# A change to a kernel

A Trainium2 kernel in raw Bass. Each change is traced through the code before it is run; then its result is given, and at the end why.

## The inputs

From the reference program:

~~~python
kernel_name = 'mk_conv_seq_d2_conv_nchw512_2d7994'
~~~

The reference program's inputs, by name, type and shape:

~~~text
x: float32 [8, 512, 32, 32]
L0_conv_gn_w: float32 [512]
L0_conv_gn_b: float32 [512]
L0_conv_qkv_w: float32 [1536, 512]
L0_conv_out_w: float32 [512, 512]
L0_conv_out_b: float32 [512]
L1_conv_gn_scale: float32 [512]
L1_conv_gn_bias: float32 [512]
L1_conv_wq: float32 [512, 512]
L1_conv_bq: float32 [512]
L1_conv_wk: float32 [512, 512]
L1_conv_bk: float32 [512]
L1_conv_wv: float32 [512, 512]
L1_conv_bv: float32 [512]
L1_conv_wp: float32 [512, 512]
L1_conv_bp: float32 [512]
~~~

## The kernel

This version passes the check below. Parts that the changes do not touch are left out, as marked.

~~~python
from contextlib import ExitStack
import concourse.bass as bass
from concourse import mybir
ALU = mybir.AluOpType
ACT = mybir.ActivationFunctionType
F32 = mybir.dt.float32
F32R = mybir.dt.float32r
AX_X = mybir.AxisListType.X
P = 128
B, C, N = 8, 512, 1024
KT = C // P
JT = N // P
HEADS, HD = 8, 64
PAIRS = HEADS // 2
QU = 256
TILES = QU // P
UNITS = N // QU
HALF = 512
TURNS = JT // 2
PROBS = 4
SCALE = float(C) ** -0.5
EPS0, EPS1 = 1e-5, 1e-6
GROUPS = 32
V_GNW, V_GNB, V_OB, V_GS, V_GB, V_BQ, V_BK, V_BV, V_BP = range(9)
W_QK, W_V, W_O, W_Q1, W_K1, W_P1, W_V1 = 0, 8, 12, 16, 20, 24, 28
S_QK, S_V, S_O, S_Q1, S_K1, S_M1 = 0, 8, 12, 16, 20, 24
CHUNKS = 28
def f(ap):
    return ap.bitcast(F32)
def wait(eng, sem, value):
    if isinstance(value, int) and value <= 0:
        return
    eng.wait_ge(sem, value)
# ... lines 34 to 36 left out
class Slots:
# ... lines 38 to 46 left out
        self.per_full, self.per_act, self.per_dve = len(w.items), w.act[-1], w.dve[-1]
# ... lines 48 to 50 left out
        for it in items:
            counts.append(counts[-1] + (it[0] in kinds))
        return counts
    def slot(self, it):
        return self.pos[it] % 2
    def full(self, b, it):
        return b * self.per_full + (len(self.pre) + self.pos[it] + 1)
    def act_done(self, b, it):
        return b * self.per_act + (self.pre_act[-1] + self.act[self.pos[it] + 1])
    def dve_done(self, b, it):
        return b * self.per_dve + (self.pre_dve[-1] + self.dve[self.pos[it] + 1])
    def act_before(self, b):
        return b * self.per_act + self.pre_act[-1]
    def dve_before(self, b):
        return b * self.per_dve + self.pre_dve[-1]
    def wait_free(self, eng, act_released, dve_released, b, it):
        n = self.pos[it] - 2
        if n < 0 and isinstance(b, int) and b == 0:
            kind = self.pre[n][0]
            n += len(self.pre)
            act, dve = self.pre_act[n + 1], self.pre_dve[n + 1]
        else:
            kind = self.items[n][0]
            back = 0 if n >= 0 else len(self.items)
            act = self.pre_act[-1] + self.act[n + back + 1] - (self.act[-1] if back else 0)
            dve = self.pre_dve[-1] + self.dve[n + back + 1] - (self.dve[-1] if back else 0)
        if kind in self.act_kinds:
            wait(eng, act_released, b * self.per_act + act)
        if kind in self.dve_kinds:
            wait(eng, dve_released, b * self.per_dve + dve)
# ... lines 81 to 85 left out
def split_weights(nc, w_in, scratch, vecs, b2):
    with ExitStack() as ctx:
        def sb(name, shape, dt=F32):
            return ctx.enter_context(nc.sbuf_tensor(name, shape, dt))
        def sem(name):
            return ctx.enter_context(nc.semaphore(name))
# ... lines 92 to 94 left out
        both = sb("w_split", [P, 2, 4, 2, HALF], F32R)
# ... lines 96 to 99 left out
        pair_in, hi_done, lo_done = sem("w_pair_in"), sem("w_hi"), sem("w_lo")
# ... lines 101 to 106 left out
        def _(sp):
            for g in range(groups):
                if g < groups - 1:
                    if g >= 2:
                        sp.wait_ge(lo_done, g - 1)
# ... lines 112 to 115 left out
                if g >= 1:
                    sp.wait_ge(lo_done, g)
                    sp.dma_start(scratch[:, 4 * g - 4:4 * g], f(both[:, (g - 1) % 2])).then_inc(stored[(g - 1) % 2], 16)
            sp.wait_ge(lo_done, groups)
# ... lines 120 to 123 left out
        def _(act):
            for g in range(groups):
# ... lines 126 to 131 left out
                nc.scalar.activation(both[:, g % 2, :, 0, :], source(g), ACT.Copy).then_inc(hi_done, 1)
        @block.vector
        def _(dve):
            for g in range(groups):
                dve.wait_ge(hi_done, g + 1)
                nc.vector.tensor_tensor(both[:, g % 2, :, 1, :], source(g), f(both[:, g % 2, :, 0, :]),
                                        ALU.subtract).then_inc(lo_done, 1)
            dve.wait_ge(bias_done, 1)
            nc.vector.tensor_tensor(b2[:], bias[:, 0:KT], vecs[:, V_BP, :], ALU.add).then_inc(b2_done, 1)
# ... lines 141 to 154 left out
class Norm:
    CHAIN = 6
    def __init__(self, nc, tag, sb, sem, eps, weight, shift, averager, minus_half):
# ... lines 158 to 169 left out
        self.halves = sem(f"{tag}_halves")
# ... lines 171 to 176 left out
        self.lo_done = sem(f"{tag}_lo_done")
    def tile_stats(self, dve, n, ct, x):
        v = self.nc.vector
        for k in range(2):
            v.bn_stats(self.stats[:, ct, k, :], x[:, k * HALF:(k + 1) * HALF]).then_inc(self.halves, 1)
        wait_apart(dve, self.halves, n * (2 * KT) + (2 * ct + 2), self.passed)
# ... lines 183 to 186 left out
    def after_means(self, dve, n, psum, released, released_count):
# ... lines 188 to 195 left out
        v.tensor_tensor(self.var[:], self.var[:], self.mv[:, :, 1], ALU.add).then_inc(self.chain, 1)
# ... lines 197 to 199 left out
    def after_vars(self, psum, released):
        self.nc.vector.tensor_scalar(self.vareps[:], psum, self.eps, None, ALU.add).then_inc(released, 1)
# ... lines 202 to 213 left out
    def tile_hi(self, act, n, ct, x, out):
        act.wait_ge(self.chain, n * self.CHAIN + 6)
        self.nc.scalar.activation(out, x, ACT.Identity, bias=self.b[:, ct:ct + 1],
                                  scale=self.a[:, ct:ct + 1]).then_inc(self.hi_done, 1)
# ... lines 218 to 222 left out
    def tile_lo(self, pool, n, ct, x, hi, out):
        pool.wait_ge(self.mid_done, n * KT + (ct + 1))
        self.nc.gpsimd.tensor_tensor(out, x, f(hi), ALU.subtract).then_inc(self.lo_done, 1)
# ... lines 226 to 229 left out
def attend_heads(nc, x, x1, scratch, vecs, tables):
    with ExitStack() as ctx:
        def sb(name, shape, dt=F32):
            return ctx.enter_context(nc.sbuf_tensor(name, shape, dt))
        def sem(name):
            return ctx.enter_context(nc.semaphore(name))
        U = HEADS * UNITS
        TILES_KEPT = 6
        LAG = 2
        BEHIND = 3
        ident = tables[:, 0:P]
        norm = Norm(nc, "gn0", sb, sem, EPS0, vecs[:, V_GNW, :], vecs[:, V_GNB, :], tables[:, P:2 * P],
# ... lines 242 to 247 left out
        q_st = sb("q_st", [P, 2, N], F32R)
        k_hi = sb("k_hi", [P, 2, N], F32R)
        k_lo = sb("k_lo", [P, 2, N], F32R)
        probs = sb("probs", [P, TILES_KEPT, N])
        pt_hi = sb("pt_hi", [P, TURNS, 2, QU], F32R)
        pt_lo = sb("pt_lo", [P, TURNS, 2, QU], F32R)
# ... lines 254 to 257 left out
        x_in = sb("x_in", [P, 2, N])
        neg_max = sb("neg_max", [P, TILES_KEPT])
        total = sb("total", [P, TILES_KEPT])
        inverse = sb("inverse", [P, TILES_KEPT])
        slot = ctx.enter_context(nc.psum_tensor("slot", [P, 2, 2 * HALF], F32))
        turn = ctx.enter_context(nc.psum_tensor("turn", [P, 2, 2, QU], F32))
        mix = ctx.enter_context(nc.psum_tensor("mix", [P, 2, HALF], F32))
        x_loaded = [sem("x_loaded0"), sem("x_loaded1")]
# ... lines 266 to 277 stand in the diff
        turn_full = sem("turn_full")
        turn_hi = sem("turn_hi")
        turn_lo = sem("turn_lo")
        mixed = sem("mixed")
        side_ready = sem("side_ready")
        mix_added = sem("mix_added")
        pair_hi = sem("pair_hi")
        pair_lo = sem("pair_lo")
        STATS_AT, MEANS_AT, VARS_AT, COEF_AT, NORM_AT = 1, 6, 8, 9, 27
        def projected_at(s):
            if s >= U:
                return HEADS, s - U
            if s % 2 == 0 and s // UNITS + 1 < HEADS:
                return s // UNITS + 1, (s % UNITS) // 2
            return None
        def order(last):
            items = []
            for s in range(U):
                items.append(("S", s, 0))
                if projected_at(s):
                    items.append(("QK",) + projected_at(s))
                items.append(("S", s, 1))
                if s < LAG:
                    items += [("V", 2 * s), ("V", 2 * s + 1)]
                if not last and s in (MEANS_AT, VARS_AT):
                    items.append(("GN", s))
            if not last:
                items += [("QK", HEADS, 0), ("QK", HEADS, 1)]
            return items + [("OUT", m) for m in range(KT)]
        pre = [("GN", "means"), ("GN", "vars"), ("QK", 0, 0), ("QK", 0, 1)]
# ... lines 308 to 316 stand in the diff
            def load_x(b, i):
                sp.dma_start(x_in[:, i % 2], x[b, i * P:(i + 1) * P, :]).then_inc(x_loaded[i % 2], 16)
            def load_qk(h):
                sp.dma_start(f(w_qk[:, h % 2].rearrange("p a k m -> p (a k m)")),
                             scratch[:, S_QK + h % HEADS].rearrange("p a n -> p (a n)")).then_inc(qk_loaded[h % 2], 16)
            def load_vo(c, chunk, loaded):
                sp.dma_start(f(w_vo[:, c]), scratch[:, chunk + c]).then_inc(loaded[c], 16)
            for i in range(KT):
                if i >= 2:
                    sp.wait_ge(norm.tiles, i - 1)
                load_x(0, i)
            for c in range(2):
                load_qk(c)
            for i in range(2):
                sp.wait_ge(norm.tiles, KT - 1 + i)
                load_x(0, i)
            for c in range(4):
                load_vo(c, S_V, v_loaded)
            for i in range(2, KT):
                sp.wait_ge(norm.lo_done, i - 1)
                load_x(0, i)
            def body(b, last):
# ... lines 339 to 349 stand in the diff
                    sp.wait_ge(slot_full, b * ring.per_full + (ring.full(0, ("QK", HEADS, 1)) - ring.per_full))
# ... lines 351 to 360 stand in the diff
                    load_vo(c, S_O, o_loaded)
                if not last:
                    for i in range(2, KT):
                        sp.wait_ge(norm.tiles, b * KT + (KT + i - 1))
                        load_x(b + 1, i)
                sp.wait_ge(slot_full, r.full(b, ("QK", 1, 1)))
                load_qk(3)
                if not last:
                    for i in range(2):
                        sp.wait_ge(norm.tiles, b * KT + (2 * KT - 1 + i))
                        load_x(b + 1, i)
                for h in range(4, HEADS if last else HEADS + 2):
                    sp.wait_ge(slot_full, r.full(b, ("QK", h - 2, 1)))
                    load_qk(h)
                if not last:
                    for i in range(2, KT):
# ... lines 377 to 394 stand in the diff
        @block.tensor
        def _(pe):
            def project_qk(r, b, h, half, kts):
                item = ("QK", h, half)
                cols = slice(half * HALF, (half + 1) * HALF)
                at = r.slot(item) if h else half
                for kt in kts:
                    if kt == 0 and half == 0:
                        pe.wait_ge(qk_loaded[h % 2], b * (8 * HEADS) + 16 * (h // 2 + 1))
                    if kt == 0 and h == 0:
                        pe.wait_ge(dve_released, half + 1)
                    if kt == 0 and h:
                        r.wait_free(pe, act_released, dve_released, b, item)
                    if h % HEADS == 0 and half == 0:
                        pe.wait_ge(norm.lo_done, (b + (h // HEADS)) * KT + (kt + 1))
                    mm = three(nc, slot[:, at, 0:HALF], w_qk[:, h % 2, 0, kt], w_qk[:, h % 2, 1, kt],
                               n_hi[:, kt, cols], n_lo[:, kt, cols], kt == 0, kt == KT - 1)
                if kt == KT - 1:
                    mm.then_inc(slot_full, 1)
            norm.mean_matmul(pe, 0, slot[:, 0, 0:KT]).then_inc(slot_full, 1)
            norm.var_matmul(pe, 0, slot[:, 1, 0:KT]).then_inc(slot_full, 1)
            pe.wait_ge(zeroed, 1)
            for half in range(2):
                project_qk(ring, 0, 0, half, range(KT))
            def body(b, last):
                r = ring_last if last else ring
                def project_v(i):
                    r.wait_free(pe, act_released, dve_released, b, ("V", i))
                    for kt in range(KT):
                        if i == 0:
                            pe.wait_ge(v_loaded[kt], b * 16 + 16)
                        for jj in range(2):
                            js = slice((2 * i + jj) * P, (2 * i + jj + 1) * P)
                            mm = three(nc, slot[:, r.slot(("V", i)), jj * HALF:(jj + 1) * HALF],
# ... lines 429 to 453 stand in the diff
                    wait(pe, turn_lo, b * (TURNS * U) + (TURNS * u + a - 1))
                    for jj in range(2):
                        for t in range(TILES):
                            mm = nc.tensor.transpose(turn[:, a % 2, jj, t * P:(t + 1) * P],
                                                     probs[:, (TILES * u + t) % TILES_KEPT,
                                                           (2 * a + jj) * P:(2 * a + jj + 1) * P], ident)
                    mm.then_inc(turn_full, 1)
                def mix_item(k):
                    u, a = k // TURNS, k % TURNS
                    pe.wait_ge(turn_lo, b * (TURNS * U) + (k + 1))
                    if k == 0:
                        pe.wait_ge(dve_released, r.dve_done(b, ("V", JT // 2 - 1)))
                    if a == 0:
                        wait(pe, mix_added, b * U + (u - 1))
                    for n, part in enumerate((pt_hi, pt_lo)):
                        for jj in range(2):
                            mm = nc.tensor.matmul(mix[:, u % 2, 0:QU], vt[:, 2 * a + jj, u // UNITS, :], part[:, a, jj, :],
                                                  start=(n == 0 and a + jj == 0),
                                                  stop=(n == 1 and a == TURNS - 1 and jj == 1))
                    mm.then_inc(mixed, 1)
                def project_out(m, pairs):
                    if 0 in pairs:
                        r.wait_free(pe, act_released, dve_released, b, ("OUT", m))
                        pe.wait_ge(o_loaded[m], b * 16 + 16)
                    w = w_vo[:, m].rearrange("p a (k m) -> p a k m", k=KT)
                    for kt in pairs:
                        if m == 0:
                            pe.wait_ge(pair_lo, b * PAIRS + (kt + 1))
                        for half in range(2):
                            cols = slice(half * HALF, (half + 1) * HALF)
                            mm = three(nc, slot[:, r.slot(("OUT", m)), cols], w[:, 0, kt], w[:, 1, kt],
                                       o_hi[:, kt, cols], o_lo[:, kt, cols], kt == 0, kt == PAIRS - 1)
                    if PAIRS - 1 in pairs:
                        mm.then_inc(slot_full, 1)
                def group_stats(s, product):
                    r.wait_free(pe, act_released, dve_released, b, ("GN", s))
                    product(pe, b + 1, slot[:, r.slot(("GN", s)), 0:KT]).then_inc(slot_full, 1)
                for s in range(U + LAG):
                    part = projected_at(s)
                    for a in range(TURNS):
                        if s >= LAG:
                            turn_item(s - LAG, a)
                            k = TURNS * (s - LAG) + a - BEHIND
                            if k >= 0:
                                mix_item(k)
# ... lines 499 to 509 stand in the diff
                        project_v(2 * s + 1)
                    if not last and s == MEANS_AT:
                        group_stats(s, norm.mean_matmul)
                    if not last and s == VARS_AT:
                        group_stats(s, norm.var_matmul)
                for k in range(TURNS * U - BEHIND, TURNS * U):
                    mix_item(k)
# ... lines 517 to 520 left out
                for m in range(2, KT):
                    project_out(m, range(PAIRS))
            over_batches(pe, body)
        @block.scalar
        def _(act):
            for ct in range(KT):
                act.wait_ge(x_loaded[ct % 2], 16 * (2 + ct // 2 + 1))
                norm.tile_hi(act, 0, ct, x_in[:, ct % 2], n_hi[:, ct])
# ... lines 529 to 539 stand in the diff
                r = ring_last if last else ring
                def v_hi(i):
                    act.wait_ge(slot_full, r.full(b, ("V", i)))
                    for jj in range(2):
                        src = slot[:, r.slot(("V", i)), jj * HALF:(jj + 1) * HALF].rearrange("p (g e d) -> p g e d", g=PAIRS, e=2)
                        dst = vt[:, 2 * i + jj].rearrange("p (g e) (w d) -> p g (e w) d", e=2, w=2)[:, :, 0:4:3]
                        done = nc.scalar.activation(dst, src, ACT.Copy)
                    done.then_inc(act_released, 1)
                def exponentials(u, t):
# ... lines 549 to 557 stand in the diff
                    act.wait_ge(turn_full, b * (TURNS * U) + (TURNS * u + a + 1))
                    wait(act, mixed, b * (TURNS * U) + (TURNS * (u - 1) + a + 1))
                    nc.scalar.activation(pt_hi[:, a], turn[:, a % 2], ACT.Copy).then_inc(turn_hi, 1)
                def sides(u):
                    odd = (u // UNITS) % 2
                    to, frm = (slice(HD, P), slice(0, HD)) if odd else (slice(0, HD), slice(HD, P))
                    act.wait_ge(mixed, b * (TURNS * U) + TURNS * (u + 1))
                    wait(act, mix_added, b * U + (u - 1))
                    nc.scalar.activation(side[to, u % 2, :], mix[frm, u % 2, 0:QU], ACT.Copy).then_inc(side_ready, 1)
                def pair_his(u):
                    g = u // (2 * UNITS)
                    act.wait_ge(mix_added, b * U + (u + 1))
                    nc.scalar.activation(o_hi[:, g, :], o_mid[:, g % 2], ACT.Copy).then_inc(pair_hi, 1)
                for s in range(U + LAG + 2):
                    turned = LAG <= s < U + LAG
                    part = projected_at(s) if s < U + (0 if last else LAG) else None
                    if turned:
                        turn_his(s - LAG, 0)
                    if LAG < s <= U:
                        exponentials(s - 1, 1)
                    if turned:
                        turn_his(s - LAG, 1)
                    if s < U and part:
# ... lines 581 to 586 stand in the diff
                        qk_hi(r, b, *part)
                    if turned:
                        turn_his(s - LAG, 3)
                    if s < LAG:
# ... lines 591 to 600 stand in the diff
                        norm.tile_hi(act, b + 1, ct, x_in[:, ct % 2], n_hi[:, ct])
            over_batches(act, body)
        @block.vector
        def _(dve):
            nc.vector.memset(f(k_lo[HD:P, :, :]), 0.0).then_inc(zeroed, 1)
            for ct in range(KT):
                dve.wait_ge(x_loaded[ct % 2], 16 * (ct // 2 + 1))
                norm.tile_stats(dve, 0, ct, x_in[:, ct % 2])
            dve.wait_ge(slot_full, 1)
            norm.after_means(dve, 0, slot[:, 0, 0:KT], dve_released, 1)
            dve.wait_ge(slot_full, 2)
            norm.after_vars(slot[:, 1, 0:KT], dve_released)
            norm.coefficients(dve, 0)
            for ct in range(KT):
# ... lines 615 to 625 stand in the diff
                qk_lo(ring, 0, 0, half)
            def body(b, last):
                r = ring_last if last else ring
                def v_lo(i):
                    dve.wait_ge(act_released, r.act_done(b, ("V", i)))
                    for jj in range(2):
                        src = slot[:, r.slot(("V", i)), jj * HALF:(jj + 1) * HALF].rearrange("p (g e d) -> p g e d", g=PAIRS, e=2)
                        heads = vt[:, 2 * i + jj].rearrange("p (g e) (w d) -> p g (e w) d", e=2, w=2)
                        done = nc.vector.tensor_tensor(heads[:, :, 1:3], src, f(heads[:, :, 0:4:3]), ALU.subtract)
                    done.then_inc(dve_released, 1)
                def maxima(u, t):
                    k = (TILES * u + t) % TILES_KEPT
                    dve.wait_ge(slot_full, r.full(b, ("S", u, t)))
                    nc.vector.tensor_reduce(neg_max[:, k:k + 1], slot[:, r.slot(("S", u, t)), :], AX_X, ALU.max,
                                            negate=True).then_inc(max_ready, 1)
                def inverses(u, t):
                    k = (TILES * u + t) % TILES_KEPT
                    dve.wait_ge(act_released, r.act_done(b, ("S", u, t)))
                    nc.vector.reciprocal(inverse[:, k:k + 1], total[:, k:k + 1]).then_inc(inverse_ready, 1)
                def turn_los(u, a):
                    dve.wait_ge(turn_hi, b * (TURNS * U) + (TURNS * u + a + 1))
                    nc.vector.tensor_tensor(pt_lo[:, a], turn[:, a % 2], f(pt_hi[:, a]), ALU.subtract).then_inc(turn_lo, 1)
                def add_sides(u):
                    own = slice(HD, P) if (u // UNITS) % 2 else slice(0, HD)
                    at = (u % UNITS) * QU
                    dve.wait_ge(side_ready, b * U + (u + 1))
                    g = u // (2 * UNITS)
                    if u % (2 * UNITS) == 0:
                        wait(dve, pair_lo, b * PAIRS + (g - 1))
                    nc.vector.tensor_tensor(o_mid[own, g % 2, at:at + QU], mix[own, u % 2, 0:QU], side[own, u % 2, :], ALU.add
# ... lines 656 to 689 stand in the diff
                        v_lo(2 * s)
                        v_lo(2 * s + 1)
                    if last:
                        continue
                    if STATS_AT <= s < STATS_AT + KT:
                        ct = s - STATS_AT
                        dve.wait_ge(x_loaded[ct % 2], x_count(b, ct))
                        norm.tile_stats(dve, b + 1, ct, x_in[:, ct % 2])
                    if s == MEANS_AT:
                        dve.wait_ge(slot_full, r.full(b, ("GN", s)))
                        norm.after_means(dve, b + 1, slot[:, r.slot(("GN", s)), 0:KT], dve_released,
                                         r.dve_done(b, ("GN", s)))
                    if s == VARS_AT:
                        dve.wait_ge(slot_full, r.full(b, ("GN", s)))
                        norm.after_vars(slot[:, r.slot(("GN", s)), 0:KT], dve_released)
                    if s == COEF_AT:
                        norm.coefficients(dve, b + 1)
                    if NORM_AT <= s < NORM_AT + KT:
                        norm.tile_mid(dve, b + 1, s - NORM_AT, x_in[:, (s - NORM_AT) % 2])
                for m in range(KT):
                    residual(m)
            over_batches(dve, body)
        @block.gpsimd
        def _(pool):
# ... lines 714 to 719 stand in the diff
                    k = (TILES * u + t) % TILES_KEPT
                    wait_apart(pool, inverse_ready, b * (TILES * U) + (TILES * u + t + 1), scale_passed)
                    nc.gpsimd.tensor_scalar(probs[:, k, :], probs[:, k, :], inverse[:, k:k + 1], 1.0,
                                            ALU.mult, ALU.mult).then_inc(probs_ready, 1)
                def pair_los(u):
                    g = u // (2 * UNITS)
                    pool.wait_ge(pair_hi, b * PAIRS + (g + 1))
                    nc.gpsimd.tensor_tensor(o_lo[:, g, :], o_mid[:, g % 2], f(o_hi[:, g, :]), ALU.subtract
                                            ).then_inc(pair_lo, 1)
                for s in range(U + LAG + 2):
                    if LAG < s <= U:
# ... lines 731 to 736 stand in the diff
                        pair_los(s - LAG - 2)
                    if not last and s == VARS_AT:
                        norm.power(pool, dve_released, r.dve_done(b, ("GN", s)))
                    if not last and NORM_AT <= s < NORM_AT + KT:
                        ct = s - NORM_AT
                        norm.tile_lo(pool, b + 1, ct, x_in[:, ct % 2], n_hi[:, ct], n_lo[:, ct])
            over_batches(pool, body)
def attend_single(nc, x1, out, scratch, vecs, b2, tables):
    with ExitStack() as ctx:
        def sb(name, shape, dt=F32):
            return ctx.enter_context(nc.sbuf_tensor(name, shape, dt))
        def sem(name):
            return ctx.enter_context(nc.semaphore(name))
        ident = tables[:, 0:P]
        norm = Norm(nc, "gn1", sb, sem, EPS1, vecs[:, V_GS, :], vecs[:, V_GB, :], tables[:, P:2 * P],
# ... lines 752 to 757 left out
        k_hi = sb("k1_hi", [P, KT, N], F32R)
# ... lines 759 to 763 left out
        probs = sb("probs1", [P, PROBS, N])
        pt_hi = sb("pt1_hi", [P, JT, QU], F32R)
        pt_lo = sb("pt1_lo", [P, JT, QU], F32R)
        x_in = sb("x1_in", [P, 2, N])
# ... lines 768 to 771 left out
        slot = ctx.enter_context(nc.psum_tensor("slot1", [P, 2, 2 * HALF], F32))
        turn = ctx.enter_context(nc.psum_tensor("turn1", [P, 2, 2, QU], F32))
        mix = ctx.enter_context(nc.psum_tensor("mix1", [P, 2, HALF], F32))
        x_loaded = [sem("x1_loaded0"), sem("x1_loaded1")]
        w_loaded = {k: sem(f"w1_loaded_{k}") for k in "qkm"}
        y_stored = [sem("y1_stored0"), sem("y1_stored1")]
        slot_full = sem("slot1_full")
        act_released = sem("act1_released")
        dve_released = sem("dve1_released")
# ... lines 781 to 784 left out
        probs_ready = sem("probs1_ready")
        turn_full = sem("turn1_full")
# ... lines 787 to 790 left out
        U = UNITS
# ... lines 792 to 803 left out
        ring = Slots(pre, order(False), ("K", "V", "Q", "S"), ("K", "V", "Q", "GN"))
        ring_last = Slots(pre, order(True), ring.act_kinds, ring.dve_kinds, ring)
        def x_count(b, k):
            return b * (8 * 3 * KT) + 16 * (KT + k // 2 + 1)
        def residual_load(last, u):
            return u if last else (4, 5, 10, 11)[u]
        block = ctx.enter_context(nc.Block())
        @block.sync
        def _(sp):
            def load_x(b, i):
                sp.dma_start(x_in[:, i % 2], x1[b, i * P:(i + 1) * P, :]).then_inc(x_loaded[i % 2], 16)
# ... lines 815 to 820 left out
            for i in range(KT):
                if i < 2:
                    sp.wait_ge(norm.tiles, KT - 1 + i)
                else:
                    sp.wait_ge(norm.lo_done, i - 1)
                load_x(0, i)
            def body(b, last):
                def residual(u):
                    sp.dma_start(x_in[:, u % 2].rearrange("p (k n) -> p k n", k=KT),
                                 x1[b, :, u * QU:(u + 1) * QU].rearrange("(k p) n -> p k n", p=P)
                                 ).then_inc(x_loaded[u % 2], 16)
                def store(u):
                    sp.wait_ge(mix_added, b * (KT * U) + KT * (u + 1))
                    sp.dma_start(out[b, :, u * QU:(u + 1) * QU].rearrange("(k p) n -> p k n", p=P),
                                 x_in[:, u % 2].rearrange("p (k n) -> p k n", k=KT)).then_inc(y_stored[u % 2], 16)
                if last:
                    for u in range(U):
                        wait(sp, y_stored[u % 2], b * 32 + 16 * (u // 2))
# ... lines 839 to 843 left out
                for i in range(KT):
                    if i >= 2:
                        sp.wait_ge(norm.tiles, b * KT + (KT + i - 1))
                    elif isinstance(b, int):
                        sp.wait_ge(norm.lo_done, KT - 1 + i)
                    else:
                        sp.wait_ge(y_stored[i], b * 32)
# ... lines 851 to 856 left out
                for i in range(KT):
                    if i < 2:
                        sp.wait_ge(y_stored[i], b * 32 + 16)
                    else:
                        sp.wait_ge(norm.lo_done, b * KT + (KT + i - 1))
                    load_x(b + 1, i)
                for u in (2, 3):
                    sp.wait_ge(norm.lo_done, b * KT + (KT + u + 1))
# ... lines 865 to 868 left out
            for k in range(2):
                sp.wait_ge(y_stored[k], 32 * B)
        @block.tensor
        def _(pe):
            norm.mean_matmul(pe, 0, slot[:, 0, 0:KT]).then_inc(slot_full, 1)
            norm.var_matmul(pe, 0, slot[:, 1, 0:KT]).then_inc(slot_full, 1)
            for k in "kmq":
                pe.wait_ge(w_loaded[k], 16)
            def body(b, last):
                r = ring_last if last else ring
                def project_k(m):
                    r.wait_free(pe, act_released, dve_released, b, ("K", m))
                    for half in range(2):
                        cols = slice(half * HALF, (half + 1) * HALF)
                        for kt in range(KT):
                            if m == 0 and half == 0:
                                pe.wait_ge(norm.lo_done, b * KT + (kt + 1))
                            ms = slice(m * P, (m + 1) * P)
                            mm = three(nc, slot[:, r.slot(("K", m)), cols], w_k[:, kt, 0, ms], w_k[:, kt, 1, ms],
                                       n_hi[:, kt, cols], n_lo[:, kt, cols], kt == 0, kt == KT - 1)
                    mm.then_inc(slot_full, 1)
                def project_v(i):
                    r.wait_free(pe, act_released, dve_released, b, ("V", i))
                    for jj in range(2):
                        js = slice((2 * i + jj) * P, (2 * i + jj + 1) * P)
                        for kt in range(KT):
                            mm = three(nc, slot[:, r.slot(("V", i)), jj * HALF:(jj + 1) * HALF],
                                       n_hi[:, kt, js], n_lo[:, kt, js], w_m[:, kt, 0, :], w_m[:, kt, 1, :],
                                       kt == 0, kt == KT - 1)
                    mm.then_inc(slot_full, 1)
                def project_q(u):
                    r.wait_free(pe, act_released, dve_released, b, ("Q", u))
                    cols = slice(u * QU, (u + 1) * QU)
                    for m in range(KT):
                        for kt in range(KT):
                            ms = slice(m * P, (m + 1) * P)
                            mm = three(nc, slot[:, r.slot(("Q", u)), m * QU:(m + 1) * QU],
                                       w_q[:, kt, 0, ms], w_q[:, kt, 1, ms],
                                       n_hi[:, kt, cols], n_lo[:, kt, cols], kt == 0, kt == KT - 1)
                    mm.then_inc(slot_full, 1)
                def scores(u, t):
                    r.wait_free(pe, act_released, dve_released, b, ("S", u, t))
                    if t == 0:
                        pe.wait_ge(act_released, r.act_done(b, ("Q", u)))
                        pe.wait_ge(dve_released, r.dve_done(b, ("Q", u)))
                    qs = slice(t * P, (t + 1) * P)
                    for half in range(2):
                        cols = slice(half * HALF, (half + 1) * HALF)
                        for kt in range(KT):
                            mm = three(nc, slot[:, r.slot(("S", u, t)), cols], q_hi[:, u % 2, kt, qs], q_lo[:, u % 2, kt, qs],
                                       k_hi[:, kt, cols], k_lo[:, kt, cols], kt == 0, kt == KT - 1)
                    mm.then_inc(slot_full, 1)
                def turns(u):
                    pe.wait_ge(probs_ready, b * (TILES * U) + TILES * (u + 1))
                    for a in range(TURNS):
                        wait(pe, turn_lo, b * (TURNS * U) + (TURNS * u + a - 1))
                        for jj in range(2):
                            for t in range(TILES):
                                mm = nc.tensor.transpose(turn[:, a % 2, jj, t * P:(t + 1) * P],
# ... lines 928 to 930 left out
                def mixes(u):
                    pe.wait_ge(turn_lo, b * (TURNS * U) + TURNS * (u + 1))
                    for ot in range(KT):
                        wait(pe, mix_added, b * (KT * U) + (KT * u + ot - 1))
                        os = slice(ot * P, (ot + 1) * P)
                        for j in range(JT):
                            mm = three(nc, mix[:, ot % 2, 0:QU], v_hi[:, j, os], v_lo[:, j, os], pt_hi[:, j, :], pt_lo[:, j, :],
# ... lines 938 to 1016 left out
        def _(dve):
# ... lines 1018 to 1027 left out
            def body(b, last):
# ... lines 1029 to 1046 left out
                def maxima(u, t):
                    k = (TILES * u + t) % PROBS
                    n = b * (TILES * U) + (TILES * u + t + 1)
                    dve.wait_ge(slot_full, r.full(b, ("S", u, t)))
                    nc.vector.tensor_reduce(neg_raw[:, k:k + 1], slot[:, r.slot(("S", u, t)), :], AX_X, ALU.max,
                                            negate=True).then_inc(raw_ready, 1)
                    dve.wait_ge(raw_ready, n)
                    nc.vector.tensor_scalar(neg_max[:, k:k + 1], neg_raw[:, k:k + 1], SCALE, None, ALU.mult
                                            ).then_inc(max_ready, 1)
                def inverses(u, t):
                    k = (TILES * u + t) % PROBS
                    dve.wait_ge(act_released, r.act_done(b, ("S", u, t)))
                    nc.vector.reciprocal(inverse[:, k:k + 1], total[:, k:k + 1]).then_inc(inverse_ready, 1)
# ... lines 1060 to 1124 left out
def two_attentions(nc, x, w_in, v_in, t_in, out):
    x1 = nc.dram_tensor("x1", (B, C, N), F32, kind="Internal").ap()
    scratch = nc.dram_tensor("w_split_dram", (P, CHUNKS, 2, HALF), F32, kind="Internal").ap()
    with ExitStack() as ctx:
        vecs = ctx.enter_context(nc.sbuf_tensor("vecs", [P, 9, KT], F32))
# ... lines 1130 to 1172 left out
~~~

## The check

Each version is built for the chip and then run in the instruction-level simulator with its race detector on. The run must end, and the outputs must be finite and agree with the reference within bounds. A version can fail by a data race, a semaphore race, a deadlock, NaN or inf, wrong values, a read of memory that it has not written, or a refusal by the build. The simulator fills memory that was never written with NaN and refuses most reads of bytes that still belong to an earlier tile. The race detector takes semaphore waits and drains, with what follows from them, as order. Queue order serves between TensorE's matmuls and transposes, except in the row-tile case below; on another engine it does not order a compute instruction's write after an earlier compute instruction's read, whatever the distance. It also counts as data races, when nothing orders them, two engines on one PSUM bank and 32-partition quadrant, reads included; two matmuls from different row tiles of one tiling mode into one bank and quadrant; and two Pool instructions in which different Q7 cores both read or both write the same 16 partitions, the cores being counted from each operand's start partition. A wait on an engine's compute instruction covers its earlier compute instructions. Most reads of SBUF or PSUM bytes last written under another tensor's name are refused, padding included.

## Change 1, to the kernel above

~~~diff
--- before.py
+++ after.py
@@ -266,12 +266,15 @@
         qk_loaded = [sem("wqk_loaded0"), sem("wqk_loaded1")]
         v_loaded = [sem(f"wv_loaded{i}") for i in range(4)]
         o_loaded = [sem(f"wo_loaded{i}") for i in range(4)]
+        r_loaded = [sem(f"residual_loaded{i}") for i in range(KT)]
         y_stored = [sem(f"y_stored{i}") for i in range(KT)]
         scale_passed = sem("scale_passed")
         zeroed = sem("zeroed")
         slot_full = sem("slot_full")
         act_released = sem("act_released")
         dve_released = sem("dve_released")
+        q_hi_ready = sem("q_hi_ready")
+        k_hi_twice = sem("k_hi_twice")
         max_ready = sem("max_ready")
         inverse_ready = sem("inverse_ready")
         probs_ready = sem("probs_ready")
@@ -308,9 +311,9 @@
         ring = Slots(pre, order(False), ("V", "QK", "S"), ("V", "QK", "GN", "OUT"))
         ring_last = Slots(pre, order(True), ring.act_kinds, ring.dve_kinds, ring)
         def x_count(b, k):
-            return b * (8 * 3 * KT) + 16 * (KT + k // 2 + 1)
-        def residual_load(last, m):
-            return m if last else 2 * KT + m
+            return b * (8 * 2 * KT) + 16 * (KT + k // 2 + 1)
+        def x1_tile(m):
+            return (4, 5, 2, 3)[m]
         block = ctx.enter_context(nc.Block())
         @block.sync
         def _(sp):
@@ -339,11 +342,7 @@
                 r = ring_last if last else ring
                 def store(m):
                     sp.wait_ge(dve_released, r.dve_done(b, ("OUT", m)))
-                    sp.dma_start(x1[b, m * P:(m + 1) * P, :], probs[:, m, :]).then_inc(y_stored[m], 16)
-                def next_v(c):
-                    if not last:
-                        sp.wait_ge(slot_full, r.full(b, ("OUT", c)))
-                        load_vo(c, S_V, v_loaded)
+                    sp.dma_start(x1[b, m * P:(m + 1) * P, :], probs[:, x1_tile(m), :]).then_inc(y_stored[m], 16)
                 if isinstance(b, int) and b == 0:
                     sp.wait_ge(slot_full, len(pre))
                 else:
@@ -351,10 +350,7 @@
                 load_qk(2)
                 if not last:
                     for i in range(2):
-                        if isinstance(b, int):
-                            sp.wait_ge(norm.lo_done, KT - 1 + i)
-                        else:
-                            sp.wait_ge(dve_released, b * ring.per_dve + (ring.dve_done(0, ("OUT", i + 2)) - ring.per_dve))
+                        sp.wait_ge(norm.lo_done, b * KT + (KT - 1 + i))
                         load_x(b + 1, i)
                 sp.wait_ge(slot_full, r.full(b, ("V", JT // 2 - 1)))
                 for c in range(4):
@@ -377,18 +373,15 @@
                         sp.wait_ge(norm.lo_done, b * KT + (KT + i - 1))
                         load_x(b + 1, i)
                 for m in range(KT):
-                    if m >= 2 or last:
-                        sp.wait_ge(dve_released, r.dve_done(b, ("OUT", m - 2)) if m >= 2 else
-                                   b * ring.per_dve + (ring.dve_done(0, ("OUT", m + 2)) - ring.per_dve))
-                    else:
-                        sp.wait_ge(norm.lo_done, b * KT + (2 * KT - 1 + m))
-                    load_x(b, m)
-                    if m >= 2:
-                        next_v(m - 2)
-                        store(m - 2)
-                for m in (2, 3):
-                    next_v(m)
-                    store(m)
+                    sp.wait_ge(turn_full, b * (TURNS * U) + TURNS * (U - (2 if m < 2 else 0)))
+                    sp.dma_start(probs[:, x1_tile(m), :], x[b, m * P:(m + 1) * P, :]).then_inc(r_loaded[m], 16)
+                for m in range(KT):
+                    if not last:
+                        sp.wait_ge(slot_full, r.full(b, ("OUT", m)))
+                        load_vo(m, S_V, v_loaded)
+                    if m >= 1:
+                        store(m - 1)
+                store(KT - 1)
             over_batches(sp, body)
             for m in range(KT):
                 sp.wait_ge(y_stored[m], 16 * B)
@@ -429,25 +422,25 @@
                                        n_hi[:, kt, js], n_lo[:, kt, js],
                                        w_vo[:, kt, 0, :], w_vo[:, kt, 1, :], kt == 0, kt == KT - 1)
                     mm.then_inc(slot_full, 1)
-                def scores(u, t, halves):
+                def scores(u, t):
                     h = u // UNITS
                     at = (u % UNITS) * QU + t * P
-                    for half in halves:
-                        if half == 0:
-                            r.wait_free(pe, act_released, dve_released, b, ("S", u, t))
-                        if u == 0 and t == 0 and half == 0:
-                            pe.wait_ge(act_released, r.act_before(b))
-                            pe.wait_ge(dve_released, r.dve_before(b))
-                        elif u % UNITS == 0 and t == 0 and half == 0:
-                            pe.wait_ge(act_released, r.act_done(b, ("QK", h, 1)))
-                            pe.wait_ge(dve_released, r.dve_done(b, ("QK", h, 1)))
+                    r.wait_free(pe, act_released, dve_released, b, ("S", u, t))
+                    if u == 0 and t == 0:
+                        pe.wait_ge(act_released, r.act_before(b))
+                        pe.wait_ge(dve_released, r.dve_before(b))
+                    elif u % UNITS == 0 and t == 0:
+                        pe.wait_ge(act_released, r.act_done(b, ("QK", h, 1)))
+                        pe.wait_ge(dve_released, r.dve_done(b, ("QK", h, 1)))
+                    if u % UNITS == 0 and t == 0:
+                        pe.wait_ge(k_hi_twice, b * (2 * HEADS) + (2 * h + 2))
+                    for half in range(2):
                         cols = slice(half * HALF, (half + 1) * HALF)
                         out = slot[:, r.slot(("S", u, t)), cols]
                         nc.tensor.matmul(out, q_st[:, h % 2, at:at + P], k_hi[:, h % 2, cols], start=True, stop=False)
                         mm = nc.tensor.matmul(out, q_st[:, h % 2, at:at + P], k_lo[:, h % 2, cols],
                                               start=False, stop=True)
-                        if half == 1:
-                            mm.then_inc(slot_full, 1)
+                    mm.then_inc(slot_full, 1)
                 def turn_item(u, a):
                     if a == 0:
                         pe.wait_ge(probs_ready, b * (TILES * U) + TILES * (u + 1))
@@ -499,11 +492,9 @@
                         if s >= U:
                             if not last:
                                 project_qk(r, b, *part, [a])
-                        elif not part:
-                            scores(s, a // 2, [a % 2])
-                        elif a in (0, 3):
-                            scores(s, a // 3, range(2))
-                        else:
+                        elif a == 0 or a == (3 if part else 2):
+                            scores(s, int(a > 0))
+                        elif part and a < 3:
                             project_qk(r, b, *part, [2 * a - 2, 2 * a - 1])
                     if s < LAG:
                         project_v(2 * s)
@@ -529,11 +520,10 @@
             def qk_hi(r, b, h, half):
                 at = r.slot(("QK", h, half)) if h else half
                 act.wait_ge(slot_full, r.full(b, ("QK", h, half)) if h else 3 + half)
-                s = slot[:, at, 0:HALF]
                 cols = slice(half * HALF, (half + 1) * HALF)
-                nc.scalar.activation(q_st[0:HD, h % 2, cols], s[0:HD], ACT.Copy, scale=SCALE)
-                nc.scalar.activation(k_hi[HD:P, h % 2, cols], s[HD:P], ACT.Copy)
-                nc.scalar.activation(k_hi[0:HD, h % 2, cols], s[HD:P], ACT.Copy).then_inc(act_released, 1)
+                nc.scalar.activation(q_st[0:HD, h % 2, cols], slot[0:HD, at, 0:HALF], ACT.Copy, scale=SCALE
+                                     ).then_inc(q_hi_ready, 1)
+                nc.scalar.activation(k_hi[HD:P, h % 2, cols], slot[HD:P, at, 0:HALF], ACT.Copy).then_inc(act_released, 1)
             for half in range(2):
                 qk_hi(ring, 0, 0, half)
             def body(b, last):
@@ -549,9 +539,10 @@
                     i = TILES * u + t
                     act.wait_ge(max_ready, b * (TILES * U) + (i + 1))
                     wait(act, turn_full, b * (TURNS * U) + TURNS * (u - 2))
-                    if i < KT:
-                        wait(act, y_stored[i], b * 16)
                     k = i % TILES_KEPT
+                    for m in range(KT):
+                        if i == x1_tile(m):
+                            wait(act, y_stored[m], b * 16)
                     nc.scalar.activation(probs[:, k, :], slot[:, r.slot(("S", u, t)), :], ACT.Exp,
                                          bias=neg_max[:, k:k + 1], accum_out=total[:, k:k + 1]).then_inc(act_released, 1)
                 def turn_his(u, a):
@@ -581,6 +572,8 @@
                         exponentials(s, 0)
                     if turned:
                         turn_his(s - LAG, 2)
+                    if 0 <= s - LAG - 1 < U:
+                        sides(s - LAG - 1)
                     if s < U and not part:
                         exponentials(s, 0)
                     if part:
@@ -591,10 +584,8 @@
                         exponentials(s, 1)
                         v_hi(2 * s)
                         v_hi(2 * s + 1)
-                    if 0 <= s - LAG - 1 < U:
-                        sides(s - LAG - 1)
-                    if s >= LAG + 2 and (s - LAG - 2) % (2 * UNITS) == 2 * UNITS - 1:
-                        pair_his(s - LAG - 2)
+                    if s >= LAG + 1 and (s - LAG - 1) % (2 * UNITS) == 2 * UNITS - 1:
+                        pair_his(s - LAG - 1)
                     if not last and NORM_AT <= s < NORM_AT + KT:
                         ct = s - NORM_AT
                         act.wait_ge(x_loaded[ct % 2], x_count(b, KT + ct))
@@ -615,11 +606,12 @@
                 norm.tile_mid(dve, 0, ct, x_in[:, ct % 2])
             def qk_lo(r, b, h, half):
                 at = r.slot(("QK", h, half)) if h else half
-                dve.wait_ge(act_released, r.act_done(b, ("QK", h, half)) if h else 1 + half)
+                dve.wait_ge(q_hi_ready, b * (2 * HEADS) + (2 * h + half + 1))
                 s = slot[:, at, 0:HALF]
                 cols = slice(half * HALF, (half + 1) * HALF)
                 nc.vector.scalar_tensor_tensor(q_st[HD:P, h % 2, cols], s[0:HD], SCALE, f(q_st[0:HD, h % 2, cols]),
                                                ALU.mult, ALU.subtract)
+                dve.wait_ge(act_released, r.act_done(b, ("QK", h, half)) if h else 1 + half)
                 nc.vector.tensor_tensor(k_lo[0:HD, h % 2, cols], s[HD:P], f(k_hi[HD:P, h % 2, cols]), ALU.subtract
                                         ).then_inc(dve_released, 1)
             for half in range(2):
@@ -656,34 +648,36 @@
                                             ).then_inc(mix_added, 1)
                 def residual(m):
                     dve.wait_ge(slot_full, r.full(b, ("OUT", m)))
-                    dve.wait_ge(x_loaded[m % 2], x_count(b, residual_load(last, m)))
-                    nc.vector.scalar_tensor_tensor(probs[:, m, :], slot[:, r.slot(("OUT", m)), :], vecs[:, V_OB, m:m + 1],
-                                                   x_in[:, m % 2], ALU.add, ALU.add).then_inc(dve_released, 1)
+                    dve.wait_ge(r_loaded[m], b * 16 + 16)
+                    y = probs[:, x1_tile(m), :]
+                    nc.vector.scalar_tensor_tensor(y, slot[:, r.slot(("OUT", m)), :], vecs[:, V_OB, m:m + 1], y,
+                                                   ALU.add, ALU.add).then_inc(dve_released, 1)
                 for s in range(U + LAG + 2):
                     turned = LAG <= s < U + LAG
                     part = projected_at(s) if s < U + (0 if last else LAG) else None
-                    if LAG < s <= U:
-                        maxima(s - 1, 1)
                     if turned:
                         turn_los(s - LAG, 0)
                     if LAG < s <= U:
                         inverses(s - 1, 1)
-                    if s >= LAG + 2:
-                        add_sides(s - LAG - 2)
-                    if s < U and part:
+                    if s < U:
                         maxima(s, 0)
                     if turned:
                         turn_los(s - LAG, 1)
-                    if s < U and not part:
-                        maxima(s, 0)
-                    if turned:
+                        if s < U and part:
+                            inverses(s, 0)
                         turn_los(s - LAG, 2)
-                    if s < U:
+                    if 0 <= s - LAG - 1 < U:
+                        add_sides(s - LAG - 1)
+                    if s < U and not (part and turned):
                         inverses(s, 0)
+                    if LAG <= s < U and not part:
+                        maxima(s, 1)
                     if part:
                         qk_lo(r, b, *part)
                     if turned:
                         turn_los(s - LAG, 3)
+                    if LAG <= s < U and part:
+                        maxima(s, 1)
                     if s < LAG:
                         maxima(s, 1)
                         inverses(s, 1)
@@ -714,6 +708,12 @@
             norm.power(pool, dve_released, 2)
             for ct in range(KT):
                 norm.tile_lo(pool, 0, ct, x_in[:, ct % 2], n_hi[:, ct], n_lo[:, ct])
+            def k_hi_again(r, b, h, half):
+                pool.wait_ge(act_released, r.act_done(b, ("QK", h, half)) if h else 1 + half)
+                cols = slice(half * HALF, (half + 1) * HALF)
+                nc.gpsimd.tensor_copy(k_hi[0:HD, h % 2, cols], f(k_hi[HD:P, h % 2, cols])).then_inc(k_hi_twice, 1)
+            for half in range(2):
+                k_hi_again(ring, 0, 0, half)
             def body(b, last):
                 r = ring_last if last else ring
                 def normalise(u, t):
@@ -731,6 +731,9 @@
                         normalise(s - 1, 1)
                     if s < U:
                         normalise(s, 0)
+                    part = projected_at(s) if s < U + (0 if last else LAG) else None
+                    if part:
+                        k_hi_again(r, b, *part)
                     if s < LAG:
                         normalise(s, 1)
                     if s >= LAG + 2 and (s - LAG - 2) % (2 * UNITS) == 2 * UNITS - 1:
~~~

### Trace

1. Hunks in diff order.
- New semaphores `r_loaded[0..3]`, `q_hi_ready`, `k_hi_twice`.
- `x_count` stride drops from 96 to 64. `x1_tile(m)` = 4, 5, 2, 3 replaces `residual_load`.
- SP: `store` reads `probs[:, x1_tile(m)]`. The first two `load_x(b+1, i)` wait on `norm.lo_done`. The residual is loaded into `probs`, behind `turn_full`.
- PE: `scores` does both halves at once and waits on `k_hi_twice`. Its place moves to a = 0 and a = 2 or 3.
- ACT: `qk_hi` loses the write of `k_hi[0:HD]` and increments `q_hi_ready`. The `y_stored` wait is remapped. `sides` and `pair_his` move earlier.
- DVE: `qk_lo` has a split wait. `residual` works in place in `probs`. The loop is reordered.
- Pool: `k_hi_again` copies `k_hi[64:128]` to `k_hi[0:64]`.

2. Counts on `x_loaded`. The prologue has 8 loads, 4 per semaphore, giving 64. Each batch now has 8 loads, 64 per semaphore. `x_count(0,0)` = 80 is the fifth load. `x_count(0,7)` = 16·(4+3+1) = 128 is the eighth. `x_count(1,0)` = 144 is the ninth. These agree.

3. Reuse of `x_in`. Load i of batch b+1 waits for `lo_done` ≥ 4b+3+i. For b = 0 that is 3 and 4, the `tile_lo` of ct = 2 and ct = 3, the last readers of slots 0 and 1. For b = 1 it is 7 and 8, the same tiles of the next normalisation. The residual no longer reads `x_in`, so no later reader exists.

4. Residual loads. U = 32. Tile i = 2u+t sits in slot i % 6: u = 29 uses 4, 5; u = 30 uses 0, 1; u = 31 uses 2, 3. For m < 2 the wait is `turn_full` ≥ 128b + 4·30, so units 0..29 are transposed and slots 4, 5 are free. For m ≥ 2 it is 128b + 128, which covers unit 31. Those transposes waited on `probs_ready`, so the Pool and ACT writes are covered too. `residual` waits for `r_loaded[m]` ≥ 16b+16, one load per batch. `store` waits for `dve_done(OUT, m)`.

5. Next batch on `probs`. `exponentials` with i = 2, 3, 4, 5 waits for `y_stored[2], [3], [0], [1]` ≥ 16b, matching `x1_tile`. Slots 0, 1 (i = 0, 1) were last read by the transposes of unit 30. The wait `turn_full` ≥ 128b − 8 covers only through unit 29. The chain `max_ready` ← `slot_full` of S(0,0) of the new batch ← earlier TensorE instructions covers unit 30. The next residual load follows the store through exp → normalise → transpose → `turn_full`.

6. Split wait in `qk_lo`: do two engines meet on one bank and quadrant? The Trainium skill, "PSUM — Partial Sum Buffer", states that different quadrants of one bank may be accessed together, the same quadrant not. After `q_hi_ready`, DVE reads `s[0:HD]` (quadrants 0, 1) while ACT may read `slot[HD:P]` (quadrants 2, 3). DVE reads `s[HD:P]` only after `act_released`. Count: 16 increments per batch. h = 8 of batch 0 gives 17, 18, and h = 1 of batch 1 gives 16+3 = 19. The sequence is continuous.

7. `k_hi_twice` count. The prologue gives 2. PE needs 16b + 2h + 2: 2 for h = 0, 16 for h = 7, 18 for b = 1, h = 0. The last is met by `part` at s = 32, 33, which Pool runs when not `last`. `projected_at` yields halves at s = 4(h−1) and 4(h−1)+2, before the scores at s = 4h.

8. Overwrite of `k_hi[0:64, h%2]` by Pool. The earlier readers are the scores of head h−2. The Pool wait on `act_released` ← `slot_full(QK, h)` covers earlier TensorE work. For h = 8 at s = 32, head 6's scores ended at s = 27. ACT's later rewrite of `k_hi[64:128]` follows Pool's read through `k_hi_twice` → scores of h → `slot_full(QK, h+2)`.

9. Pool operands: SBUF only, 64 partitions, input from partition 64, output from 0. Whether the builder accepts different start partitions on Pool, the Trainium skill does not say; the check's wording counts cores from each operand's start partition. The output is the F32R tensor, as with `o_lo` in `pair_los`.

10. Neighbours on Pool. The copy reads partitions 64..127 with cores 0..3 counted from its start: partitions 64..79 go to core 0. It writes 0..63 with cores 0..3. `normalise` reads `probs` and `inverse` from partition 0, so partitions 64..79 go to core 4. Both read the same 16 partitions with different cores, which the check counts as a race unless ordered. The writes agree: core 0 has 0..15 in both.

11. Is the pair ordered? `normalise(s,0)` precedes `k_hi_again`, whose sole wait is `act_done(QK, h, half)`. At s = 0, part = (1, 0). ACT runs exp(0,0), then `qk_hi`. Its wait `slot_full(QK,1,0)` depends on PE's `project_qk` at a = 1, 2. No `turn_item` runs for s < LAG, so PE has waited on no `probs_ready`. Nothing in the chain covers the completion of `normalise(0,0)`. In the other direction, `normalise(0,1)` waits on `inverse_ready`, which comes through S(0,1) from PE. PE waited on `k_hi_twice` ≥ 2 only, while this copy is increment 3. `wait_apart` is left out; its arguments `inverse_ready` and `scale_passed` do not name `k_hi_twice` or `probs_ready`. The Trainium skill, "GPSIMD Engine Reference", states that consecutive Pool instructions are no barrier between cores. The pair is unordered on the printed lines.

12. Prologue copies. They follow `tile_lo` ct = 3, and `project_qk` waited `lo_done` ≥ 4 before `slot_full` 3, so those are ordered. The two copies use the same core mapping. `normalise(0,0)` follows scores(0,0), which waited for `k_hi_twice` ≥ 2. The first exposed pair is therefore at s = 0 of batch 0.

13. Cycles in the new order, turned s. DVE `maxima(s,0)` needs PE a = 0: turn(s−2,0), mix of (s−3,1), then scores(s,0), whose slot was released by exp(s−1,0), in step s−1, for an even s. For an odd s the item two back is QK(s−1), released in s−1. For part steps, QK waits on S(s−1,1), whose exp runs early in step s after `maxima(s−1,1)` at the end of s−1. `sides(s−3)` needs mix (s−3,3), issued at PE a = 2 after turn(s−2,2), which needs `turn_lo` of (s−2,0) and (s−2,1), earlier on DVE. `maxima(s,1)` at non-part steps needs PE a = 2, whose slot waits on exp(s,0); ACT reaches it after `sides`, which does not wait on that maximum. `pair_his(s−3)` needs `add_sides(s−3)` in the same step. No cycle appears.

14. `side` and `mix` reuse keep their waits on `mix_added` and `side_ready`. At s = 34, `sides(31)`, `add_sides(31)` and `pair_his(31)` run; `pair_los(31)` follows at s = 35. SP's tail waits on OUT items that need nothing from SP beyond `r_loaded`, issued first.

15. Weighing. Counts, slot reuse and PSUM quadrants close. The remaining fault is the partition-shifted Pool copy beside `normalise`, with no wait between them at s = 0, on every schedule. A refusal by the build is possible but unsupported by the printed lines. The forecast is a data race between the two Pool instructions.

Verdict before the run: it fails with a data race (chance of passing: 25 in 100).

### Result

The version failed with a data race.

~~~text
RaceCondition: Serialization hazard (Pool instruction with Q7 core 4 reading SBUF partitions 64-79 then Pool instruction with Q7 core 0 reading SBUF partitions 64-79): the earlier instruction is Pool instruction #13 and engine Pool is only synchronized with Pool instructions through #12 when the current instruction issues; two Q7 cores both reading, or both writing, the same 16 SBUF partitions at the same time can corrupt data and hang the Pool engine (seen on trn2 hardware). Make the Pool engine wait for the earlier instruction's completion before it issues the current one.
Earlier instruction:
I-13266 :  PL TensorScalarPtr out=[dt.float32@probs_set:[[6144, 128], [1, 1024]]] in=[dt.float32@probs_set:[[6144, 128], [1, 1024]], dt.float32@inverse_set:[[6, 128], [1, 1]], 1] op0=AluOpType.mult reverse0=False op1=AluOpType.mult reverse1=False apply_transpose=False is_tensor_scalar_addr=False is_scalar_tensor_tensor=False is_tensor_tensor_scan=False negate_second_output=False  update:S[probs_ready]++1
Current instruction:
I-13268 :  PL TensorCopy wait:S[act_released]>=4 out=[dt.float32r@k_hi_set+1024:[[2048, 64], [1, 512]]] in=[dt.float32@k_hi_set+132096:[[2048, 64], [1, 512]]]  update:S[k_hi_twice]++1
~~~

## Trying a fix

Step 11 found it: Pool #13, `normalise(0,0)`, reads partitions 64-79 with core 4. The `TensorCopy` behind `act_released` >= 4 reads them with core 0 while Pool is synchronised only through #12. The copy needs a wait before it and, for the later Pool instructions, one after it.

~~~diff
--- before.py
+++ after.py
@@ -713,4 +713,5 @@
                 cols = slice(half * HALF, (half + 1) * HALF)
                 nc.gpsimd.tensor_copy(k_hi[0:HD, h % 2, cols], f(k_hi[HD:P, h % 2, cols])).then_inc(k_hi_twice, 1)
+                pool.wait_ge(k_hi_twice, b * (2 * HEADS) + (2 * h + half + 1))
             for half in range(2):
                 k_hi_again(ring, 0, 0, half)
@@ -734,4 +735,5 @@
                     part = projected_at(s) if s < U + (0 if last else LAG) else None
                     if part:
+                        pool.wait_ge(probs_ready, b * (TILES * U) + min(2 * s + 1, TILES * U))
                         k_hi_again(r, b, *part)
                     if s < LAG:
~~~

Before the copy of step s, Pool has issued 2s + 1 normalisations of the batch, and 64 at s = 32 and 33; that wait also covers earlier Pool work. The second wait counts 1, 2 in the prologue and 16b + 2h + half + 1 later. Both await work already issued, so they add no cycle. The new risk is a wrong count; a data race or deadlock elsewhere in the reordered loops may have been hidden. Chance of passing: 72 in 100.

The patched version passed the check.

The run confirms that the two waits remove the reported race and that no other fault stops the check; the patched version was not run on a chip. It cures the fault and keeps the copy on Pool. It gives up the overlap of each copy with its Pool neighbours. No run tested either wait alone. Between the two prologue copies, whose cores agree, the wait after the copy is more order than needed.

## Why change 1 failed

Two Pool instructions in which different Q7 cores both read, or both write, the same 16 partitions race unless a wait or a drain orders them, even when the tensors differ. The rule comes from the check, and the message adds corruption and hangs on trn2. The Trainium skill, "GPSIMD Engine Reference", says that consecutive Pool instructions are no barrier between cores. Before the change ScalarE wrote `k_hi[0:HD]`, and the operands of the printed Pool instructions all started at partition 0, so each partition had one core.

The trace in hindsight. Steps 10 to 12 decided it and named the reported pair.

Step 8 holds: head 6 is units 24..27, so its scores did end at s = 27. Step 13 is false in "needs `turn_lo` of (s−2,0) and (s−2,1)" for turn(s−2,2): its wait is 4u + 1, so (s−2,0) alone; the mix needs `turn_lo` of (s−3,3). It is also false in "whose slot waits on exp(s,0)" at non-part steps: `wait_free` looks two items back, and two before S(s,1) is S(s−1,1), released by exp(s−1,1), or the GN item at s = 7 and 9 when not `last`. Its "For an odd s the item two back is QK(s−1)" fails at s = 29 and 31, where step s−1 has no QK item, and at s = 7 and 9 when a GN item stands between; for the even s = 2 the item two back is V(2). Its "QK waits on S(s−1,1)" fails at s = 2, where the item two back is V(3), and at s = 32 and 33 when not `last`, where it is S(31,0) and S(31,1). The finding of no cycle stands, since the patched version keeps these waits and passed. Step 14 leaves out `o_loaded`, which `project_out` also waits on and which SP loads earlier in the batch. Step 2's "64 per semaphore" holds.

Step 11 rested partly on the left-out `wait_apart`; the message confirms that `normalise(0,0)` was uncovered when the copy issued. The other direction, a copy before a later `normalise`, was reported by no run; the patch orders it too. Step 9's doubt is settled: the build accepted the shifted Pool copy. The trace named no second fault, and the patched version showed none.

To carry over. When a change puts on Pool an instruction whose operand starts at a different partition than its neighbours' operands, map cores from each start partition. Where different cores both read, or both write, the same 16 partitions, check that a wait or a drain covers completion of the earlier instruction before the later one issues, for the neighbours before it and after it, even when the tensors differ and both only read.
